# A change to a kernel

A Trainium2 kernel in raw Bass for eight cores. Each change is traced through the code before it is run; then its result is given, and at the end why.

## The inputs

The reference program's inputs, by name, type and shape, before any split over the cores:

~~~text
L0_attn_hidden_states: float32 [8, 512, 128]
L0_attn_Wq: float32 [128, 128]
L0_attn_bq: float32 [128]
L0_attn_Wk: float32 [128, 128]
L0_attn_bk: float32 [128]
L0_attn_Wv: float32 [128, 128]
L0_attn_bv: float32 [128]
L0_attn_Wo: float32 [128, 128]
L0_attn_bo: float32 [128]
L0_attn_dist_emb: float32 [73, 8]
L0_ffn_Win: float32 [128, 64]
L0_ffn_bin_: float32 [64]
L0_ffn_W1: float32 [64, 16]
L0_ffn_b1: float32 [64, 16]
L0_ffn_W2: float32 [64, 16]
L0_ffn_b2: float32 [64]
L0_ffn_Wout: float32 [64, 128]
L0_ffn_bout: float32 [128]
~~~

## The kernel

This version passes the check below. Lines that stand in the diff are not repeated here, as marked.

~~~python
from contextlib import ExitStack
import numpy as np
import concourse.bass as bass
from concourse import mybir
from concourse.bass_utils import run_bass_kernel_spmd
F32 = mybir.dt.float32
F16 = mybir.dt.float16
ALU = mybir.AluOpType
ACT = mybir.ActivationFunctionType
AX_X = mybir.AxisListType.X
NCORES = 8
L, H = 512, 128
NH, D = 16, 8
LEFT, RIGHT = 64, 8
NPOS = LEFT + RIGHT + 1
M, INNER = 64, 16
P = 128
LT = L // P
LN_EPS = 1e-5
SCALE = float(D) ** -0.5
VW = 16
GQ = 16
NPAIR = L // GQ
HG = NH // 2
CH = 64
NCH = L // CH
GC = CH // GQ
BQ = 32
NEXP = NCH * LT
# ... lines 30 to 37 stand in the diff
KW = KL + L
KT0 = RTILE - RBEG
TW = KW - KT0
TL = L - RTILE
YOFF = P + LEFT - J
YL = YOFF + P
YROFF = -J
# ... lines 45 to 58 stand in the diff
AHEAD = 8
ROW, SUMS, TURN, OUT = range(4)
def events():
    ev = [(GC * c + GC - 1 if c in (0, NCH - 1) else GC * c + GC, ROW, c) for c in range(NCH)]
    for lt in range(LT):
        done = AHEAD + 2 * LT * lt + 2 * LT + 1
        ev += [(done + 1, SUMS, lt), (done + 2, TURN, lt), (done + 3, OUT, lt)]
    return sorted(ev)
EVENTS = events()
NSTEP = EVENTS[-1][0] + 1
def ring_slots():
    pair, event, n = {}, {}, 0
    for k in range(NSTEP):
        if k < NPAIR:
            pair[k] = n
            n += 2
        for step, what, i in EVENTS:
            if step == k:
                event[what, i] = n
                n += 1
    return pair, event
PAIR_SLOT, EVENT_SLOT = ring_slots()
def in_band(rt, first, n):
    lt = first // P
    if rt == lt:
        return True
    if rt < lt:
# ... lines 86 to 94 stand in the diff
        def pb(name, shape):
            return ctx.enter_context(nc.psum_tensor(name, shape, F32))
        def sem(name):
            return ctx.enter_context(nc.semaphore(name))
        base = sb("base", [P, LT, H])
        ew = sb("ew", [P, E_END])
# ... lines 101 to 107 stand in the diff
        std = sb("std", [P, LT])
        tmp = sb("tmp", [P, 3, LT])
        rstd = sb("rstd", [P, LT])
# ... lines 111 to 118 stand in the diff
        kl = sb("kl", [P, TW], F16)
        bqc = sb("bqc", [P, NH, NBLK], F16)
# ... lines 121 to 129 stand in the diff
        rden = sb("rden", [P, NH])
        onorm = sb("onorm", [P, NH, D])
        oT = sb("oT", [P, P])
        mcol = sb("mcol", [P, NCH, 2, GC])
        mrow = sb("mrow", [2 * GC, 2, P], F16)
        rows = sb("rows", [P, H])
        s_in = sb("s_in", [P, L // 2])
        relu = sb("relu", [P, INNER, L // 2])
        gT = sb("gT", [P, L // 2])
        ps_a = pb("ps_a", [P, NA, L])
        ps_b = pb("ps_b", [P, 4, L])
        ps_o = pb("ps_o", [P, L])
        ident = ew[:, E_ID:E_ID + P]
# ... lines 143 to 154 stand in the diff
        a_full, a_free, b_full, e_done = sem("a_full"), sem("a_free"), sem("b_full"), sem("e_done")
        p_done, o_free, s_rec = sem("p_done"), sem("o_free"), sem("s_rec")
        r_full, g_mul, g_add, d_out = sem("r_full"), sem("g_mul"), sem("g_add"), sem("d_out")
# ... lines 158 to 195 stand in the diff
                    sp.wait_ge(a_free, EVENT_SLOT[OUT, n] + 1)
                    sp.dma_start(out[n * P:(n + 1) * P], base[:, n]).then_inc(d_out, 16)
# ... lines 198 to 240 stand in the diff
                    nc.gpsimd.tensor_tensor(relu[:, n - 8:n], relu[:, n - 8:n], w2[:, n - 8:n], ALU.mult).then_inc(g_mul, 1)
                pool.wait_ge(g_mul, 2)
                for i in range(NADD):
                    n = INNER >> i + 1
                    if i:
                        pool.wait_ge(g_add, i)
                    nc.gpsimd.tensor_tensor(relu[:, 0:n], relu[:, 0:n], relu[:, n:2 * n], ALU.add).then_inc(g_add, 1)
                pool.wait_ge(g_add, NADD)
                nc.gpsimd.tensor_scalar(gT[:], relu[:, 0], 1.0, col(COL_B2), ALU.mult, ALU.add).then_inc(g_add, 1)
                pool.wait_ge(c_xn, LT)
                pool.wait_ge(c_rows, 1)
                nc.gpsimd.tensor_tensor(base[:], base[:], rows[:].unsqueeze(1).broadcast_to([P, LT, H]), ALU.add).then_inc(c_base, 1)
            @block.tensor
            def _(pe):
                def max_pair(p):
                    n = PAIR_SLOT[p]
# ... lines 257 to 263 stand in the diff
                        if k1 > k0:
                            for s, bank in order:
                                rows64 = slice(64 * s, 64 * s + 64)
                                w = bd[rows64].rearrange("p b h j u -> p (b h j) u")[:, :, p]
                                nc.tensor.matmul(ps_a[:, bank, k0:k1], w, kh[rows64, off + k0:off + k1], start=(k0 == 0), stop=True,
                                                 skip_group_check=True, tile_position=(64 * s, 0))
                    for s, bank in order[::-1]:
                        for b in range(GQ // J):
# ... lines 272 to 280 stand in the diff
                    lt = c * CH // P
                    k0 = RTILE * (rt - 1) if rt > lt else TL + P * rt
                    y0 = YL + P * rt + YROFF if rt > lt else P * rt + YOFF
                    if i >= 2:
# ... lines 285 to 302 stand in the diff
                        pe.wait_ge(o_free, lt)
                    pe.wait_ge(e_done, LT * (2 * lt + 1) + rt + 1)
                    for h in range(NH):
                        m = nc.tensor.matmul(ps_o[32 * (h % 4):32 * (h % 4) + VW, h // 4 * P:(h // 4 + 1) * P], vrow[:, rt, h],
                                             prob[:, lt % 2, rt, :, h], start=(rt == 0 and h < 4), stop=(rt == LT - 1),
                                             skip_group_check=True, tile_position=(0, 32 * (h % 4)))
                    m.then_inc(p_done, 1)
                def event(what, i):
                    n = EVENT_SLOT[what, i]
                    ps = ps_a[:, n % NA]
                    if n >= NA:
                        pe.wait_ge(a_free, n + 1 - NA)
                    if what == ROW:
                        pe.wait_ge(a_free, PAIR_SLOT[GC * i + GC - 1] + 2)
                        m = nc.tensor.transpose(ps[0:2 * GC, 0:P], mcol[:, i].rearrange("p s g -> p (s g)"), ident)
                    if what == SUMS:
                        pe.wait_ge(o_free, i + 1)
                        for qd in range(4):
                            m = nc.tensor.transpose(ps[:, qd * P:(qd + 1) * P], osb[:, qd * P:(qd + 1) * P], ident)
                    if what == TURN:
                        pe.wait_ge(a_free, EVENT_SLOT[SUMS, i] + 1)
                        m = nc.tensor.transpose(ps[:, 0:P], onorm[:].rearrange("p h d -> p (h d)"), ident)
                    if what == OUT:
                        pe.wait_ge(a_free, EVENT_SLOT[TURN, i] + 1)
                        pe.wait_ge(g_add, NADD + 1)
                        nc.tensor.matmul(ps[:, 0:P], oT[:], lw[:, L_WO:L_WO + H], start=True, stop=False)
                        o = L_WOUT + i // 2 * H
                        m = nc.tensor.matmul(ps[:, 0:P], gT[:, i % 2 * P:(i % 2 + 1) * P], lw[:, o:o + H], start=False, stop=True)
                    m.then_inc(a_full, 1)
                pe.wait_ge(d_early, 16)
                for n in range(LT):
                    pe.wait_ge(c_xn, n + 1)
                    nc.tensor.transpose(ps_b[:, n, 0:P], xn[:, n], ident).then_inc(t_full, 1)
# ... lines 336 to 376 stand in the diff
                        values(i // (2 * LT), i % (2 * LT))
                    for step, what, i in EVENTS:
                        if step == k and what != ROW:
                            event(what, i)
            @block.vector
            def _(dve):
                def event(what, i):
                    n = EVENT_SLOT[what, i]
                    ps = ps_a[:, n % NA]
                    dve.wait_ge(a_full, n + 1)
                    if what == ROW:
                        if i >= 2:
                            dve.wait_ge(d_m[i % 2], 16 * GC * (i // 2))
                        nc.vector.tensor_copy(mrow[:, i % 2].rearrange("u (h b j) -> u h b j", h=HG, j=J),
                                              ps[0:2 * GC, 0:P].rearrange("u (b h j) -> u h b j", h=HG, j=J)).then_inc(a_free, 1)
                    if what == SUMS:
                        sums = ps.rearrange("p (h i) -> p h i", h=NH)
                        nc.vector.reciprocal(rden[:], sums[:, :, D]).then_inc(s_rec, 1)
# ... lines 395 to 409 stand in the diff
                for n in range(LT):
                    m = nc.vector.bn_stats(stats[:, n], base[:, n])
                m.then_inc(c_stats, 1)
                dve.wait_ge(c_stats, 1)
                for n in range(LT):
                    m = nc.vector.bn_aggr(mv[:, n], stats[:, n])
                m.then_inc(c_stats, 1)
                dve.wait_ge(c_stats, 2)
                nc.vector.tensor_scalar(var[:], mv[:, :, 1], LN_EPS, None, ALU.add).then_inc(c_var, 1)
                dve.wait_ge(c_var, 2)
                nc.vector.reciprocal(tmp[:, 0], std[:]).then_inc(c_rstd, 1)
                dve.wait_ge(c_rstd, 1)
                nc.vector.scalar_tensor_tensor(out=tmp[:, 1], in0=tmp[:, 0], scalar=-0.5, in1=tmp[:, 0], op0=ALU.mult, op1=ALU.mult).then_inc(c_rstd, 1)
                dve.wait_ge(c_rstd, 2)
                nc.vector.tensor_tensor(tmp[:, 2], tmp[:, 1], var[:], ALU.mult).then_inc(c_rstd, 1)
                dve.wait_ge(c_rstd, 3)
                nc.vector.scalar_tensor_tensor(out=rstd[:], in0=tmp[:, 2], scalar=1.5, in1=tmp[:, 0], op0=ALU.add, op1=ALU.mult).then_inc(c_rstd, 1)
                dve.wait_ge(c_rstd, 4)
                for n in range(LT):
                    nc.vector.tensor_scalar(xn[:, n], base[:, n], mv[:, n, 0:1], rstd[:, n:n + 1], ALU.subtract, ALU.mult).then_inc(c_xn, 1)
                for n in (1, 3):
# ... lines 431 to 461 stand in the diff
                        for i, s in enumerate((1, 0)):
                            dve.wait_ge(a_full, n + i + 1)
                            nc.vector.tensor_reduce(mcol[:, k // GC, s, k % GC:k % GC + 1], ps_a[:, (n + i) % NA], AX_X, ALU.max,
                                                    negate=True).then_inc(a_free, 1)
                    for step, what, i in EVENTS:
                        if step == k:
                            event(what, i)
            @block.scalar
            def _(act):
                act.dma_start(ew[:], early).then_inc(d_early, 16)
                act.wait_ge(d_early, 16)
                nc.scalar.activation(warm[:, 0:1], ew[:, E_ID:E_ID + 1], ACT.Sqrt)
                act.wait_ge(c_var, 1)
                nc.scalar.activation(std[:], var[:], ACT.Sqrt).then_inc(c_var, 1)
# ... lines 476 to 504 stand in the diff
                act.wait_ge(d_late, 16)
                for k in range(INNER):
                    nc.scalar.activation(relu[:, k], s_in[:], ACT.Relu, bias=lw[:, L_B1 + k:L_B1 + k + 1],
                                         scale=lw[:, L_W1 + k:L_W1 + k + 1]).then_inc(r_full, 1)
                def take_sums(lt):
                    act.wait_ge(p_done, LT * (lt + 1))
                    if lt:
                        act.wait_ge(a_free, EVENT_SLOT[SUMS, lt - 1] + 1)
                    nc.scalar.copy(osb[:], ps_o[:]).then_inc(o_free, 1)
                for i in range(NEXP):
                    c, rt = i // LT, i % LT
                    lt = c * CH // P
                    act.wait_ge(b_full, i + 1)
# ... lines 518 to 525 stand in the diff
def lay_out(a):
    def f(name):
# ... lines 528 to 548 stand in the diff
    shapes = (("x", [L, H]), ("early", [P, E_END]), ("late", [P, L_END]), ("toep_raw", [P, YLEN]))
    ins = [nc.dram_tensor(n, s, F32, kind="ExternalInput").ap() for n, s in shapes]
    build(nc, *ins, nc.dram_tensor("out", [L, H], F32, kind="ExternalOutput").ap())
    return nc
def kernel(**inputs):
    hidden = np.asarray(inputs["L0_attn_hidden_states"])
    weights = lay_out(inputs)
    per_core = [{"x": np.ascontiguousarray(hidden[c]), **weights} for c in range(NCORES)]
    r = run_bass_kernel_spmd(build_program(), per_core, core_ids=list(range(NCORES)))
    return np.stack([r.results[c]["out"] for c in range(NCORES)])
~~~

## The check

Each version is built for the chip and then run in the instruction-level simulator with its race detector on. The run must end, and the outputs must be finite and agree with the reference within bounds. A version can fail by a data race, a semaphore race, a deadlock, NaN or inf, wrong values, a read of memory that it has not written, or a refusal by the build. The simulator fills memory that was never written with NaN and refuses most reads of bytes that still belong to an earlier tile.

## Change 1, to the kernel above

~~~diff
--- before.py
+++ after.py
@@ -30,8 +30,8 @@
 J = 4
 NBLK = L // J
 CB = CH // J
-ROWS = 3 * J * D
-U0 = 2 * J * D
+PARTS = 4
+MROW = 3 * 2 * D
 RBEG = GQ + RIGHT
 RTILE = P
 KR, KL = 0, L - RBEG
@@ -45,14 +45,15 @@
 YR = P + J
 YLEN = YL + YR
 E_WQ, E_WK, E_ID, E_COL = 0, H, 2 * H, 3 * H
-COL_BQ, COL_BK, COL_EL, COL_ER, COL_BIN, COL_B2 = range(6)
-NCOL = 6
+COL_BQ, COL_BK, COL_EL, COL_ER, COL_BIN, COL_B2, COL_BV = range(7)
+NCOL = 7
 E_M4 = E_COL + NCOL
 E_M8 = E_M4 + J
-E_END = E_M8 + HG
+E_TL, E_TR, E_LO, E_NLO = (E_M8 + HG + n for n in range(4))
+E_END = E_M8 + HG + 4
 L_WV, L_WO, L_WIN, L_WOUT = 0, H, 2 * H, 2 * H + M
 L_ROW = L_WOUT + 2 * H
-L_W1 = L_ROW + 3 * H
+L_W1 = L_ROW + 2 * H
 L_B1, L_W2 = L_W1 + INNER, L_W1 + 2 * INNER
 L_END = L_W1 + 3 * INNER
 NA = 3
@@ -86,9 +87,8 @@
         return rt * P + P - 1 > first - LEFT
     return rt * P < first + n - 1 + RIGHT
 def build(nc, x, early, late, toep_raw, out):
-    qj_d = [nc.dram_tensor(f"q_blocks_{n}", [J, D, NH, NBLK], F16, kind="Internal").ap() for n in ("hi", "lo")]
-    qn_d = [nc.dram_tensor(f"q_heads_{n}", [4, 4, D, L], F16, kind="Internal").ap() for n in ("hi", "lo")]
-    k_d = [nc.dram_tensor(f"keys_{n}", [4, 32, TW], F16, kind="Internal").ap() for n in ("hi", "lo")]
+    q_d = [nc.dram_tensor(f"q_heads_{n}", [2, 4, 2, D, L], F16, kind="Internal").ap() for n in ("hi", "lo")]
+    k_d = [nc.dram_tensor(f"keys_{n}", [2, 4, 2 * D, TW], F16, kind="Internal").ap() for n in ("hi", "lo")]
     with ExitStack() as ctx:
         def sb(name, shape, dt=F32):
             return ctx.enter_context(nc.sbuf_tensor(name, shape, dt))
@@ -101,7 +101,8 @@
         lw = sb("lw", [P, L_END])
         traw = sb("traw", [P, YLEN])
         toep = sb("toep", [P, YLEN], F16)
-        colc = sb("colc", [P, 3])
+        tlow = sb("tlow", [P, YLEN], F16)
+        colc = sb("colc", [P, 5])
         stats = sb("stats", [P, LT, 6])
         mv = sb("mv", [P, LT, 2])
         var = sb("var", [P, LT])
@@ -111,8 +112,6 @@
         warm = sb("warm", [P, 2])
         xn = sb("xn", [P, LT, H])
         xT = sb("xT", [P, L])
-        qjh = sb("qjh", [P, J, NBLK], F16)
-        qjl = sb("qjl", [P, J, NBLK], F16)
         qnh = sb("qnh", [P, L], F16)
         qnl = sb("qnl", [P, L], F16)
         kh = sb("kh", [P, KW], F16)
@@ -121,9 +120,11 @@
         bq3 = sb("bq3", [P, NBLK, NH, J], F16)
         m4h = sb("m4h", [P, J], F16)
         qbh = sb("qbh", [P, GQ // J, J, NPAIR], F16)
+        qbl = sb("qbl", [P, GQ // J, J, NPAIR], F16)
+        sel = sb("sel", [P, 2, NH, PARTS, D], F16)
         bd = sb("bd", [P, GQ // J, HG, J, NPAIR], F16)
         kst = sb("kst", [P, 4, TW], F16)
-        qbd = sb("qbd", [P, 4, 4, L], F16)
+        qbd = sb("qbd", [P, 4, 2, L], F16)
         vrow = sb("vrow", [P, LT, NH, VW])
         prob = sb("prob", [P, 2, LT, P // BQ, NH, BQ])
         osb = sb("osb", [P, L])
@@ -143,12 +144,13 @@
         def col(n):
             return ew[:, E_COL + n:E_COL + n + 1]
         d_x, d_early, d_late, d_toep = sem("d_x"), sem("d_early"), sem("d_late"), sem("d_toep")
-        d_bqc, d_kst, d_qbd = [sem(f"d_bqc{a}") for a in range(3)], sem("d_kst"), sem("d_qbd")
-        d_qj, d_qn, d_k = ([sem(f"{n}_{x}") for x in ("hi", "lo")] for n in ("d_qj", "d_qn", "d_k"))
+        d_kst, d_qbd = sem("d_kst"), sem("d_qbd")
+        d_q, d_k = ([sem(f"{n}_{x}") for x in ("hi", "lo")] for n in ("d_q", "d_k"))
         c_stats, c_var, c_rstd, c_col, c_xn = sem("c_stats"), sem("c_var"), sem("c_rstd"), sem("c_col"), sem("c_xn")
         t_full, c_xTa, c_xTd = sem("t_full"), sem("c_xTa"), sem("c_xTd")
-        q_full, k_full, v_full, s_full = sem("q_full"), sem("k_full"), sem("v_full"), sem("s_full")
-        c_qh, c_ql, c_kh, c_kl, c_toep, c_toepl = (sem(n) for n in ("c_qh", "c_ql", "c_kh", "c_kl", "c_toep", "c_toepl"))
+        q_full, k_full, v_full, s_full, b_sel = sem("q_full"), sem("k_full"), sem("v_full"), sem("s_full"), sem("b_sel")
+        c_qn, c_qnl, c_qbl, c_kh, c_kl, c_toep, c_toepl = (sem(n) for n in ("c_qn", "c_qnl", "c_qbl", "c_kh", "c_kl", "c_toep", "c_toepl"))
+        c_sel, c_bqc = sem("c_sel"), sem("c_bqc")
         c_v, c_s, c_base, c_rows, c_m4 = sem("c_v"), sem("c_s"), sem("c_base"), sem("c_rows"), sem("c_m4")
         c_qb, c_bd, c_qbd0, c_kst0, c_po = sem("c_qb"), sem("c_bd"), sem("c_qbd0"), sem("c_kst0"), sem("c_po")
         c_bq0, c_bqp = sem("c_bq0"), sem("c_bqp")
@@ -158,38 +160,35 @@
         d_m = [sem("d_m0"), sem("d_m1")]
         NQDMA = 12
         NADD = INNER.bit_length() - 1
-        def store_blocks(eng, x, src):
-            for j in range(J):
-                eng.dma_start(qj_d[x][j].rearrange("d h b -> h d b"), src[:, j]).then_inc(d_qj[x], 16)
-        def load_blocks(eng, a, x):
-            eng.dma_start(bqc[32 * a:32 * a + 32], qj_d[x].rearrange("j d h b -> (j d) h b")).then_inc(d_bqc[a], 16)
         def load_diagonal(eng, a, x):
-            for r in range(4):
-                row = 32 * a + 8 * r
-                eng.dma_start(qbd[row:row + D, :, r], qn_d[x][:, r].rearrange("s d q -> d s q")).then_inc(d_qbd, 16)
+            for g in range(2):
+                for r in range(2):
+                    row = 64 * g + 2 * D * a + D * r
+                    eng.dma_start(qbd[row:row + D, :, r], q_d[x][g, :, r].rearrange("s d q -> d s q")).then_inc(d_qbd, 16)
         def load_keys(eng, a, x):
-            eng.dma_start(kst[32 * a:32 * a + 32], k_d[x].rearrange("s r k -> r s k")).then_inc(d_kst, 16)
+            for g in range(2):
+                row = 64 * g + 2 * D * a
+                eng.dma_start(kst[row:row + 2 * D], k_d[x][g].rearrange("s r k -> r s k")).then_inc(d_kst, 16)
         with nc.Block() as block:
             @block.sync
             def _(sp):
                 sp.dma_start(base[:], x.rearrange("(t p) f -> p t f", p=P)).then_inc(d_x, 16)
                 sp.dma_start(traw[:], toep_raw).then_inc(d_toep, 16)
                 sp.dma_start(lw[:], late).then_inc(d_late, 16)
-                sp.wait_ge(c_qh, 1)
-                store_blocks(sp, 0, qjh)
-                sp.wait_ge(d_qj[0], 16 * J)
-                load_blocks(sp, 2, 0)
-                sp.wait_ge(c_ql, 1)
-                store_blocks(sp, 1, qjl)
-                load_blocks(sp, 0, 0)
-                sp.wait_ge(d_qj[1], 16 * J)
-                load_blocks(sp, 1, 1)
+                sp.wait_ge(c_qn, 1)
+                sp.dma_start(q_d[0].rearrange("g s r d q -> (g s r d) q"), qnh[:]).then_inc(d_q[0], 16)
+                sp.wait_ge(c_qnl, 1)
+                sp.dma_start(q_d[1].rearrange("g s r d q -> (g s r d) q"), qnl[:]).then_inc(d_q[1], 16)
+                sp.wait_ge(d_q[0], 16)
+                sp.wait_ge(c_qbd0, 1)
+                load_diagonal(sp, 0, 0)
+                load_diagonal(sp, 1, 0)
+                sp.wait_ge(d_q[1], 16)
+                load_diagonal(sp, 2, 1)
                 for c in range(NCH):
                     sp.wait_ge(a_free, EVENT_SLOT[ROW, c] + 1)
-                    if c == 0:
-                        sp.wait_ge(c_qbd0, 4)
                     for u in range(GC):
-                        dst = bass.AP(qbd, 96 * 16 * L + CH * c + GQ * u, [[16 * L, 1], [L, NH], [1, GQ]])
+                        dst = bass.AP(qbd, MROW * 8 * L + CH * c + GQ * u, [[64 * 8 * L, 2], [L, HG], [1, GQ]])
                         src = bass.AP(mrow, u * 2 * P + c % 2 * P, [[GC * 2 * P, 2], [GQ, HG], [1, GQ]])
                         sp.dma_start(dst, src).then_inc(d_m[c % 2], 16)
                 for n in range(LT):
@@ -198,43 +197,25 @@
                 sp.wait_ge(d_out, 16 * LT)
             @block.gpsimd
             def _(pool):
-                nc.gpsimd.memset(kst[96:P].rearrange("p s k -> p (s k)"), 1.0).then_inc(c_kst0, 1)
-                pool.wait_ge(c_kst0, 1)
-                for s in range(4):
-                    nc.gpsimd.memset(qbd[:, s].rearrange("p r q -> p (r q)").bitcast(F32), 0.0).then_inc(c_qbd0, 1)
+                ones = float(np.array([0x3C003C00], np.uint32).view(np.float32)[0])
+                nc.gpsimd.memset(kst[:].rearrange("p s k -> p (s k)").bitcast(F32), ones).then_inc(c_kst0, 1)
+                nc.gpsimd.memset(sel[:].rearrange("p x h a d -> p (x h a d)").bitcast(F32), 0.0).then_inc(c_sel, 1)
+                nc.gpsimd.memset(qbd[:].rearrange("p s r q -> p (s r q)").bitcast(F32), 0.0).then_inc(c_qbd0, 1)
                 pool.wait_ge(d_early, 16)
                 nc.gpsimd.tensor_copy(m4h[:], ew[:, E_M4:E_M4 + J]).then_inc(c_m4, 1)
+                pool.wait_ge(c_sel, 1)
+                for x, a in ((0, 0), (0, 1), (1, 2)):
+                    nc.gpsimd.tensor_copy(sel[:, x, :, a], ident.rearrange("p (h d) -> p h d", d=D)).then_inc(c_sel, 1)
                 pool.wait_ge(d_late, 16)
-                nc.gpsimd.tensor_tensor(rows[:], lw[:, L_ROW + H:L_ROW + 2 * H], lw[:, L_ROW + 2 * H:L_ROW + 3 * H], ALU.add).then_inc(c_rows, 1)
-                pool.wait_ge(c_qh, 2)
-                pool.dma_start(qn_d[0].rearrange("s r d q -> (s r d) q"), qnh[:]).then_inc(d_qn[0], 16)
-                pool.wait_ge(d_qn[0], 16)
-                pool.wait_ge(c_qbd0, 4)
-                load_diagonal(pool, 0, 0)
-                load_diagonal(pool, 1, 0)
-                pool.wait_ge(c_ql, 2)
-                pool.dma_start(qn_d[1].rearrange("s r d q -> (s r d) q"), qnl[:]).then_inc(d_qn[1], 16)
-                pool.wait_ge(d_qn[1], 16)
-                load_diagonal(pool, 2, 1)
+                nc.gpsimd.tensor_tensor(rows[:], lw[:, L_ROW:L_ROW + H], lw[:, L_ROW + H:L_ROW + 2 * H], ALU.add).then_inc(c_rows, 1)
                 pool.wait_ge(c_m4, 1)
-                def spread(first, r0, r1):
-                    b = slice(first, first + 8)
-                    shape = [r1 - r0, 8, NH, J]
-                    nc.gpsimd.tensor_tensor(bq3[r0:r1, b], bqc[r0:r1, :, b].rearrange("p h b -> p b h").unsqueeze(3).broadcast_to(shape),
-                                            m4h[r0:r1].unsqueeze(1).unsqueeze(1).broadcast_to(shape), ALU.mult).then_inc(c_bqp, 1)
-                for a in range(3):
-                    pool.wait_ge(d_bqc[a], 16)
-                pool.wait_ge(c_rows, 1)
-                for first in (CB, CB + 8):
-                    spread(first, 0, ROWS)
-                pool.wait_ge(c_bqp, 2)
-                for first in (0, 8):
-                    spread(first, 0, U0)
-                pool.wait_ge(c_bqp, 4)
-                for c in range(2, NCH):
-                    for first in (CB * c, CB * c + 8):
-                        spread(first, 0, ROWS)
-                pool.wait_ge(c_bqp, 2 * NCH)
+                pool.wait_ge(c_bqc, 4)
+                for n in range(1, NCH):
+                    for first in (CB * n, CB * n + 8):
+                        b = slice(first, first + 8)
+                        shape = [P, 8, NH, J]
+                        nc.gpsimd.tensor_tensor(bq3[:, b], bqc[:, :, b].rearrange("p h b -> p b h").unsqueeze(3).broadcast_to(shape),
+                                                m4h[:].unsqueeze(1).unsqueeze(1).broadcast_to(shape), ALU.mult).then_inc(c_bqp, 1)
                 w2 = lw[:, L_W2:L_W2 + INNER].unsqueeze(2).broadcast_to([P, INNER, L // 2])
                 for i, n in enumerate((8, INNER)):
                     pool.wait_ge(r_full, n)
@@ -257,7 +238,7 @@
                     if n + 1 >= NA:
                         pe.wait_ge(a_free, n + 2 - NA)
                     if p % GC == 0 and p > 0:
-                        pe.wait_ge(c_bqp, 2 if p == GC else 4 + 2 * (p // GC - 1))
+                        pe.wait_ge(c_bqp, 2 * (p // GC))
                     c1 = min(L, GQ * p + RBEG)
                     order = ((0, (n + 1) % NA), (1, n % NA))
                     for k0, k1, off in ((0, c1, KL), (c1, L, KR - RBEG)):
@@ -272,9 +253,9 @@
                             q0 = GQ * p + J * b
                             k0 = max(0, q0 - LEFT)
                             y = k0 - q0 + YOFF
-                            m = nc.tensor.matmul(ps_a[32 * b:32 * b + 32, bank, k0:c1], bq3[U0:ROWS, q0 // J, HG * s:HG * s + HG].rearrange("p h j -> p (h j)"),
-                                                 toep[U0:ROWS, y:y + c1 - k0], start=False, stop=True, skip_group_check=True,
-                                                 tile_position=(U0, 32 * b))
+                            m = nc.tensor.matmul(ps_a[32 * b:32 * b + 32, bank, k0:c1], bq3[:, q0 // J, HG * s:HG * s + HG].rearrange("p h j -> p (h j)"),
+                                                 toep[:, y:y + c1 - k0], start=False, stop=True, skip_group_check=True,
+                                                 tile_position=(0, 32 * b))
                         m.then_inc(a_full, 1)
                 def exp_unit(i):
                     c, rt = i // LT, i % LT
@@ -285,18 +266,28 @@
                         pe.wait_ge(e_done, i - 1)
                     if rt == 0:
                         pe.wait_ge(d_m[c % 2], 16 * GC * (c // 2 + 1))
-                    banks = [ps_b[:, 2 * (i % 2) + n].rearrange("p (h q) -> p h q", q=BQ) for n in range(2)]
-                    for s in range(4):
-                        for n in range(2):
-                            q0 = CH * c + BQ * n
-                            m = nc.tensor.matmul(banks[n][:, 4 * s:4 * s + 4], kst[:, s, k0:k0 + P], qbd[:, s, :, q0:q0 + BQ],
-                                                 start=(s == 0), stop=True, skip_group_check=True)
-                    for n in range(2):
-                        for b in range(BQ // J):
-                            q0 = CH * c + BQ * n + J * b
-                            if in_band(rt, q0, J):
-                                m = nc.tensor.matmul(banks[n][:, :, J * b:J * b + J], toep[0:ROWS, y0 - q0:y0 - q0 + P],
-                                                     bq3[0:ROWS, q0 // J], start=False, stop=True, skip_group_check=True)
+                    q0, bank = CH * c, 2 * (i % 2)
+                    blocks = [q for q in range(q0, q0 + CH, J) if in_band(rt, q, J)]
+                    if not blocks:
+                        for s in range(4):
+                            for g in range(2):
+                                rows64 = slice(64 * g, 64 * g + 64)
+                                m = nc.tensor.matmul(ps_b[:, bank + g, 2 * CH * s:2 * CH * (s + 1)].rearrange("p (r q) -> p r q", r=2),
+                                                     kst[rows64, s, k0:k0 + P], qbd[rows64, s, :, q0:q0 + CH],
+                                                     start=(s == 0), stop=True, skip_group_check=True, tile_position=(64 * g, 0))
+                    else:
+                        banks = [ps_b[:, bank + n].rearrange("p (h q) -> p h q", q=BQ) for n in range(2)]
+                        for turn in range(2):
+                            for s in range(4):
+                                for g in range(2):
+                                    n = (g + turn) % 2
+                                    rows64, h = slice(64 * g, 64 * g + 64), 8 * g + 2 * s
+                                    m = nc.tensor.matmul(banks[n][:, h:h + 2], kst[rows64, s, k0:k0 + P], qbd[rows64, s, :, q0 + BQ * n:q0 + BQ * (n + 1)],
+                                                         start=(turn == 0 and s == 0), stop=True, skip_group_check=True, tile_position=(64 * g, 0))
+                            for q in blocks[turn * len(blocks) // 2:(turn + 1) * len(blocks) // 2]:
+                                n, at = (q - q0) // BQ, q % BQ
+                                m = nc.tensor.matmul(banks[n][:, :, at:at + J], toep[:, y0 - q:y0 - q + P], bq3[:, q // J],
+                                                     start=False, stop=True, skip_group_check=True)
                     m.then_inc(b_full, 1)
                 def values(lt, rt):
                     if rt == 0 and lt:
@@ -336,41 +327,55 @@
                 pe.wait_ge(c_xTa, 2)
                 pe.wait_ge(c_xTd, 2)
                 nc.tensor.matmul(ps_a[:, 0], ew[:, E_WQ:E_WQ + H], xT[:], start=True, stop=True).then_inc(q_full, 1)
-                nc.tensor.matmul(ps_a[:, 1], ew[:, E_WK:E_WK + H], xT[:], start=True, stop=True).then_inc(k_full, 1)
+                nc.tensor.matmul(ps_a[:, 2], ew[:, E_WK:E_WK + H], xT[:], start=True, stop=True).then_inc(k_full, 1)
+                pe.wait_ge(c_sel, 4)
+                for x in range(2):
+                    if x:
+                        pe.wait_ge(c_qbl, 1)
+                    else:
+                        pe.wait_ge(c_qb, 1)
+                    for h in range(NH):
+                        for j in range(J):
+                            o = h % 4 * NBLK
+                            m = nc.tensor.matmul(ps_b[32 * j:32 * j + 32, h // 4, o:o + NBLK].rearrange("p (b u) -> p b u", b=GQ // J),
+                                                 sel[:, x, h].rearrange("p a d -> p (a d)"), (qbl if x else qbh)[:, :, j],
+                                                 start=(x == 0 and h % 4 == 0), stop=True, skip_group_check=True, tile_position=(0, 32 * j))
+                m.then_inc(b_sel, 1)
                 pe.wait_ge(d_late, 16)
-                for n in range(LT):
-                    m = nc.tensor.matmul(ps_b[:, 0, n * P:(n + 1) * P], xT[:, n * P:(n + 1) * P], lw[:, L_WV:L_WV + H],
-                                         start=(n == 0), stop=True, skip_group_check=True)
-                m.then_inc(v_full, 1)
+                pe.wait_ge(c_po, 2)
                 for h in range(2):
-                    m = nc.tensor.matmul(ps_b[M * h:M * h + M, 1, 0:L // 2], lw[:, L_WIN:L_WIN + M], xT[:, h * (L // 2):(h + 1) * (L // 2)],
+                    m = nc.tensor.matmul(ps_o[M * h:M * h + M, 0:L // 2], lw[:, L_WIN:L_WIN + M], xT[:, h * (L // 2):(h + 1) * (L // 2)],
                                          start=True, stop=True)
                 m.then_inc(s_full, 1)
                 pe.wait_ge(c_bd, 1)
                 pe.wait_ge(c_kh, 2)
-                pe.wait_ge(c_ql, 2)
-                pe.wait_ge(c_kl, 2)
-                pe.wait_ge(c_toep, 2)
+                pe.wait_ge(c_qbl, 1)
+                pe.wait_ge(c_qnl, 1)
+                pe.wait_ge(c_toepl, 2)
                 pe.wait_ge(c_bq0, 1)
                 for k in range(NSTEP):
+                    if k == 1:
+                        pe.wait_ge(c_bq0, 2)
+                        pe.wait_ge(c_kl, 2)
                     if k < NPAIR:
                         max_pair(k)
+                    if k == 1:
+                        pe.wait_ge(c_bqc, 4)
+                        for n in range(LT):
+                            m = nc.tensor.matmul(ps_b[:, 0, n * P:(n + 1) * P], xT[:, n * P:(n + 1) * P], lw[:, L_WV:L_WV + H],
+                                                 start=(n == 0), stop=True, skip_group_check=True)
+                        m.then_inc(v_full, 1)
                     for step, what, i in EVENTS:
                         if step == k and what == ROW:
                             event(what, i)
                     i = k - AHEAD
                     if i == 0:
-                        pe.wait_ge(d_kst, 16 * 3)
-                        pe.wait_ge(c_kst0, 1)
+                        pe.wait_ge(d_kst, 16 * 6)
                         pe.wait_ge(d_qbd, 16 * NQDMA)
-                        pe.wait_ge(c_toepl, 2)
-                        pe.wait_ge(c_bqp, 4)
                         pe.wait_ge(c_v, 1)
+                        pe.wait_ge(c_po, 1)
                         pe.wait_ge(c_s, 1)
-                        pe.wait_ge(c_po, 1)
                     if 0 <= i < NEXP:
-                        if i % LT == 0 and i > 0:
-                            pe.wait_ge(c_bqp, 4 + 2 * (i // LT - 1))
                         exp_unit(i)
                     i -= LT + 1
                     if 0 <= i < NEXP and i % (2 * LT) < LT:
@@ -395,15 +400,15 @@
                         dve.wait_ge(s_rec, i + 1)
                         nc.vector.tensor_tensor(onorm[:], sums[:, :, 0:D], rden[:].unsqueeze(2).broadcast_to([P, NH, D]), ALU.mult).then_inc(a_free, 1)
                     if what == TURN:
-                        nc.vector.tensor_copy(oT[:], ps[:, 0:P]).then_inc(a_free, 1)
+                        nc.vector.tensor_scalar(oT[:], ps[:, 0:P], col(COL_BV), None, ALU.add).then_inc(a_free, 1)
                     if what == OUT:
                         dve.wait_ge(c_base, 1)
                         nc.vector.tensor_tensor(base[:, i], base[:, i], ps[:, 0:P], ALU.add).then_inc(a_free, 1)
                 nc.vector.memset(vrow[:, :, :, D:VW], 1.0).then_inc(c_po, 1)
                 nc.vector.memset(ps_o[:], 0.0).then_inc(c_po, 1)
                 dve.wait_ge(d_early, 16)
-                nc.vector.tensor_scalar(colc[:, 0:1], col(COL_EL), -1.0, None, ALU.mult).then_inc(c_col, 1)
-                nc.vector.tensor_scalar(colc[:, 1:2], col(COL_ER), -1.0, None, ALU.mult).then_inc(c_col, 1)
+                for n, e in enumerate((E_TL, E_TR)):
+                    nc.vector.tensor_scalar(colc[:, n:n + 1], ew[:, e:e + 1], ew[:, E_NLO:E_NLO + 1], None, ALU.mult).then_inc(c_col, 1)
                 nc.vector.scalar_tensor_tensor(out=colc[:, 2:3], in0=col(COL_ER), scalar=col(COL_EL), in1=col(COL_BK),
                                                op0=ALU.subtract, op1=ALU.add).then_inc(c_col, 1)
                 dve.wait_ge(d_x, 16)
@@ -431,31 +436,33 @@
                     dve.wait_ge(t_full, n + 1)
                     nc.vector.tensor_copy(xT[:, n * P:(n + 1) * P], ps_b[:, n, 0:P]).then_inc(c_xTd, 1)
                 dve.wait_ge(c_toep, 2)
-                for y0, y1, e in ((0, YL, COL_EL), (YL, YLEN, COL_ER)):
-                    nc.vector.scalar_tensor_tensor(out=toep[0:32, y0:y1], in0=traw[0:32, y0:y1], scalar=ew[0:32, E_COL + e:E_COL + e + 1],
-                                                   in1=toep[0:32, y0:y1], op0=ALU.subtract, op1=ALU.subtract).then_inc(c_toepl, 1)
+                for y0, y1, e in ((0, YL, E_TL), (YL, YLEN, E_TR)):
+                    nc.vector.scalar_tensor_tensor(out=toep[:, y0:y1], in0=traw[:, y0:y1], scalar=ew[:, e:e + 1],
+                                                   in1=tlow[:, y0:y1], op0=ALU.subtract, op1=ALU.subtract).then_inc(c_toepl, 1)
                 dve.wait_ge(c_qb, 1)
-                for h in range(HG):
+                for h in range(HG // 2):
+                    nc.vector.tensor_scalar(bd[:, :, h], qbh[:], ew[:, E_M8 + h:E_M8 + h + 1], None, ALU.mult)
+                dve.wait_ge(c_qn, 1)
+                nc.vector.scalar_tensor_tensor(out=qbl[:], in0=ps_a[:, 0].rearrange("p (u b j) -> p b j u", b=GQ // J, j=J), scalar=col(COL_BQ), in1=qbh[:],
+                                               op0=ALU.add, op1=ALU.subtract).then_inc(c_qbl, 1)
+                nc.vector.scalar_tensor_tensor(out=qnl[:], in0=ps_a[:, 0], scalar=col(COL_BQ), in1=qnh[:], op0=ALU.add, op1=ALU.subtract).then_inc(c_qnl, 1)
+                for h in range(HG // 2, HG):
                     m = nc.vector.tensor_scalar(bd[:, :, h], qbh[:], ew[:, E_M8 + h:E_M8 + h + 1], None, ALU.mult)
                 m.then_inc(c_bd, 1)
-                dve.wait_ge(c_qh, 2)
-                nc.vector.scalar_tensor_tensor(out=qjl[:], in0=ps_a[:, 0].rearrange("p (b j) -> p j b", j=J), scalar=col(COL_BQ), in1=qjh[:],
-                                               op0=ALU.add, op1=ALU.subtract).then_inc(c_ql, 1)
-                nc.vector.scalar_tensor_tensor(out=qnl[:], in0=ps_a[:, 0], scalar=col(COL_BQ), in1=qnh[:], op0=ALU.add, op1=ALU.subtract).then_inc(c_ql, 1)
                 dve.wait_ge(c_kh, 2)
-                nc.vector.scalar_tensor_tensor(out=kl[:, 0:TL], in0=ps_a[:, 1, RTILE:L], scalar=colc[:, 2:3], in1=kh[:, KT0:KL],
+                nc.vector.scalar_tensor_tensor(out=kl[:, 0:TL], in0=ps_a[:, 2, RTILE:L], scalar=colc[:, 2:3], in1=kh[:, KT0:KL],
                                                op0=ALU.add, op1=ALU.subtract).then_inc(c_kl, 1)
-                nc.vector.scalar_tensor_tensor(out=kl[:, TL:TW], in0=ps_a[:, 1], scalar=col(COL_BK), in1=kh[:, KL:KW],
+                dve.wait_ge(b_sel, 1)
+                dve.wait_ge(c_m4, 1)
+                for u0, u1 in ((0, 1), (1, GC)):
+                    for u in range(u0, u1):
+                        shape = [P, GQ // J, NH, J]
+                        m = nc.vector.tensor_tensor(bq3[:, u * GQ // J:(u + 1) * GQ // J],
+                                                    ps_b[:].rearrange("p n (h b u) -> p b (n h) u", h=4, b=GQ // J)[:, :, :, u].unsqueeze(3).broadcast_to(shape),
+                                                    m4h[:].unsqueeze(1).unsqueeze(1).broadcast_to(shape), ALU.mult)
+                    m.then_inc(c_bq0, 1)
+                nc.vector.scalar_tensor_tensor(out=kl[:, TL:TW], in0=ps_a[:, 2], scalar=col(COL_BK), in1=kh[:, KL:KW],
                                                op0=ALU.add, op1=ALU.subtract).then_inc(c_kl, 1)
-                dve.wait_ge(d_bqc[2], 16)
-                dve.wait_ge(c_m4, 1)
-                shape = [32, CB, NH, J]
-                nc.vector.tensor_tensor(bq3[U0:ROWS, 0:CB], bqc[U0:ROWS, :, 0:CB].rearrange("p h b -> p b h").unsqueeze(3).broadcast_to(shape),
-                                        m4h[U0:ROWS].unsqueeze(1).unsqueeze(1).broadcast_to(shape), ALU.mult).then_inc(c_bq0, 1)
-                dve.wait_ge(v_full, 1)
-                nc.vector.tensor_tensor(vrow[:, :, :, 0:D], ps_b[:, 0].rearrange("p (n h d) -> p n h d", n=LT, h=NH),
-                                        lw[:, L_ROW:L_ROW + H].unsqueeze(1).broadcast_to([P, LT, H]).rearrange("p n (h d) -> p n h d", h=NH),
-                                        ALU.add).then_inc(c_v, 1)
                 for k in range(NSTEP):
                     if k < NPAIR:
                         n = PAIR_SLOT[k]
@@ -476,29 +483,35 @@
                 nc.scalar.activation(warm[:, 1:2], ew[:, E_ID:E_ID + 1], ACT.Exp)
                 act.wait_ge(d_toep, 16)
                 act.wait_ge(c_col, 2)
-                nc.scalar.activation(toep[:, 0:YL], traw[:, 0:YL], ACT.Identity, bias=colc[:, 0:1], scale=1.0).then_inc(c_toep, 1)
-                nc.scalar.activation(toep[:, YL:YLEN], traw[:, YL:YLEN], ACT.Identity, bias=colc[:, 1:2], scale=1.0).then_inc(c_toep, 1)
+                lo = ew[:, E_LO:E_LO + 1]
+                nc.scalar.activation(tlow[:, 0:YL], traw[:, 0:YL], ACT.Identity, bias=colc[:, 0:1], scale=lo).then_inc(c_toep, 1)
+                nc.scalar.activation(tlow[:, YL:YLEN], traw[:, YL:YLEN], ACT.Identity, bias=colc[:, 1:2], scale=lo).then_inc(c_toep, 1)
                 for n in (0, 2):
                     act.wait_ge(t_full, n + 1)
                     nc.scalar.copy(xT[:, n * P:(n + 1) * P], ps_b[:, n, 0:P]).then_inc(c_xTa, 1)
                 act.wait_ge(q_full, 1)
-                nc.scalar.activation(qjh[:], ps_a[:, 0].rearrange("p (b j) -> p j b", j=J), ACT.Identity, bias=col(COL_BQ), scale=1.0).then_inc(c_qh, 1)
                 nc.scalar.activation(qbh[:], ps_a[:, 0].rearrange("p (u b j) -> p b j u", b=GQ // J, j=J), ACT.Identity, bias=col(COL_BQ),
                                      scale=1.0).then_inc(c_qb, 1)
-                nc.scalar.activation(qnh[:], ps_a[:, 0], ACT.Identity, bias=col(COL_BQ), scale=1.0).then_inc(c_qh, 1)
+                nc.scalar.activation(qnh[:], ps_a[:, 0], ACT.Identity, bias=col(COL_BQ), scale=1.0).then_inc(c_qn, 1)
                 act.wait_ge(k_full, 1)
                 act.wait_ge(c_col, 3)
-                nc.scalar.activation(kh[:, KL:KW], ps_a[:, 1], ACT.Identity, bias=col(COL_BK), scale=1.0).then_inc(c_kh, 1)
-                nc.scalar.activation(kh[:, KR:KL], ps_a[:, 1, RBEG:L], ACT.Identity, bias=colc[:, 2:3], scale=1.0).then_inc(c_kh, 1)
+                nc.scalar.activation(kh[:, KL:KW], ps_a[:, 2], ACT.Identity, bias=col(COL_BK), scale=1.0).then_inc(c_kh, 1)
+                nc.scalar.activation(kh[:, KR:KL], ps_a[:, 2, RBEG:L], ACT.Identity, bias=colc[:, 2:3], scale=1.0).then_inc(c_kh, 1)
                 act.wait_ge(c_kh, 2)
-                act.dma_start(k_d[0].rearrange("s r k -> (s r) k"), kh[:, KT0:KW]).then_inc(d_k[0], 16)
+                act.dma_start(k_d[0].rearrange("g s r k -> (g s r) k"), kh[:, KT0:KW]).then_inc(d_k[0], 16)
                 act.wait_ge(s_full, 1)
-                nc.scalar.activation(s_in[:], ps_b[:, 1, 0:L // 2], ACT.Identity, bias=col(COL_BIN), scale=1.0).then_inc(c_s, 1)
-                act.wait_ge(c_kl, 2)
-                act.dma_start(k_d[1].rearrange("s r k -> (s r) k"), kl[:]).then_inc(d_k[1], 16)
+                nc.scalar.activation(s_in[:], ps_o[:, 0:L // 2], ACT.Identity, bias=col(COL_BIN), scale=1.0).then_inc(c_s, 1)
                 act.wait_ge(d_k[0], 16)
+                act.wait_ge(c_kst0, 1)
                 load_keys(act, 0, 0)
                 load_keys(act, 2, 0)
+                act.wait_ge(c_bq0, 2)
+                for n in range(4):
+                    nc.scalar.copy(bqc[:, 4 * n:4 * n + 4].rearrange("p h (u b) -> p h b u", b=GQ // J), ps_b[:, n].rearrange("p (h b u) -> p h b u", h=4, b=GQ // J)).then_inc(c_bqc, 1)
+                act.wait_ge(c_kl, 2)
+                act.dma_start(k_d[1].rearrange("g s r k -> (g s r) k"), kl[:]).then_inc(d_k[1], 16)
+                act.wait_ge(v_full, 1)
+                nc.scalar.copy(vrow[:, :, :, 0:D], ps_b[:, 0].rearrange("p (n h d) -> p n h d", n=LT, h=NH)).then_inc(c_v, 1)
                 act.wait_ge(d_k[1], 16)
                 load_keys(act, 1, 1)
                 act.wait_ge(c_s, 1)
@@ -518,8 +531,13 @@
                     if lt >= 2:
                         act.wait_ge(p_done, LT * (lt - 2) + rt + 1)
                     q = c % 2 * 2
-                    nc.scalar.activation(prob[:, lt % 2, rt, q:q + 2], ps_b[:, 2 * (i % 2):2 * (i % 2) + 2].rearrange("p n (h q) -> p n h q", q=BQ),
-                                         ACT.Exp, scale=SCALE).then_inc(e_done, 1)
+                    dst = prob[:, lt % 2, rt, q:q + 2]
+                    src = ps_b[:, 2 * (i % 2):2 * (i % 2) + 2].rearrange("p n m -> p (n m)")
+                    if any(in_band(rt, first, J) for first in range(c * CH, c * CH + CH, J)):
+                        dst, src = dst.rearrange("p n h q -> p (n h q)"), src
+                    else:
+                        dst, src = dst.rearrange("p n h q -> p h n q"), src.rearrange("p (h n q) -> p h n q", n=2, q=BQ)
+                    nc.scalar.activation(dst, src, ACT.Exp, scale=SCALE).then_inc(e_done, 1)
                     if i % (2 * LT) == 1 and i > 1:
                         take_sums(i // (2 * LT) - 1)
                 take_sums(LT - 1)
@@ -528,21 +546,25 @@
         return np.asarray(a[name])
     emb = f("L0_attn_dist_emb")
     p = np.arange(P)
+    part = p // D % PARTS
+    low = (part == 1).astype(np.float32)
     early = np.concatenate([
         f("L0_attn_Wq").T, f("L0_attn_Wk").T, np.eye(P, dtype=np.float32),
         f("L0_attn_bq")[:, None], f("L0_attn_bk")[:, None], emb[0][p % D][:, None], emb[NPOS - 1][p % D][:, None],
         f("L0_ffn_bin_")[p % M][:, None], f("L0_ffn_b2")[p % M][:, None],
-        (p[:, None] // D % J == np.arange(J)).astype(np.float32),
-        (p[:, None] // D % HG == np.arange(HG)).astype(np.float32)], axis=1)
+        f("L0_attn_bv")[:, None], (p[:, None] // 32 == np.arange(J)).astype(np.float32),
+        (p[:, None] // D % HG == np.arange(HG)).astype(np.float32),
+        np.where(part < 3, emb[0][p % D], 0)[:, None], np.where(part < 3, emb[NPOS - 1][p % D], 0)[:, None],
+        low[:, None], -low[:, None]], axis=1)
     wout = np.zeros((P, 2, H), np.float32)
     for h in range(2):
         wout[M * h:M * h + M, h] = f("L0_ffn_Wout")
-    rows = [np.broadcast_to(f(n)[None], (P, H)) for n in ("L0_attn_bv", "L0_attn_bo", "L0_ffn_bout")]
+    rows = [np.broadcast_to(f(n)[None], (P, H)) for n in ("L0_attn_bo", "L0_ffn_bout")]
     inner = [np.concatenate([f(n)] * 2, axis=0) for n in ("L0_ffn_W1", "L0_ffn_b1", "L0_ffn_W2")]
     late = np.concatenate([f("L0_attn_Wv").T, f("L0_attn_Wo").T, f("L0_ffn_Win"), wout.reshape(P, 2 * H), *rows, *inner], axis=1)
     y = np.concatenate([np.arange(YL) - YOFF, np.arange(YR) - YROFF])
-    at = np.clip(y[None] - (p // D % J)[:, None], -LEFT, RIGHT) + LEFT
-    raw = emb[at, (p % D)[:, None]]
+    at = np.clip(y[None] - (p // 32)[:, None], -LEFT, RIGHT) + LEFT
+    raw = np.where(part[:, None] < 3, emb[at, (p % D)[:, None]], 0).astype(np.float32)
     return {n: np.ascontiguousarray(v) for n, v in (("early", early), ("late", late), ("toep_raw", raw))}
 def build_program():
     nc = bass.Bass("TRN2", target_bir_lowering=False)
~~~

### Trace

1. The diff, in order.
 - Constants: PARTS 4, MROW 48; COL_BV, E_TL, E_TR, E_LO, E_NLO added; L_ROW shortened to two rows.
 - DRAM: `qj_d`, `qn_d` become `q_d` [2,4,2,D,L]; `k_d` becomes [2,4,16,TW].
 - SBUF: `tlow`, `qbl`, `sel` added; `qjh`, `qjl` go; `qbd` halves.
 - Semaphores: c_qn, c_qnl, c_qbl, c_sel, c_bqc, b_sel, d_q are new.
 - sync: query stores, diagonal loads, max rows.
 - gpsimd: three memsets, `sel`, spreads for chunks 1 to 7.
 - tensor: full-row band term in `max_pair`; `exp_unit` in two row tiles; K in ps_a bank 2; selection matmuls in ps_b; s in ps_o; V at k=1.
 - vector: `toep` from `tlow`, `qbl`, `qnl`, `bq3` chunk 0, bias in TURN.
 - scalar: `tlow`, `bqc`, `vrow`, two exp layouts.
 - host: new early columns and Toeplitz rows.

2. Host columns. Early concatenates 3·128, seven columns, 4, 8, then TL, TR, low, -low; E_END = E_M8+8+4 agrees. Late has two rows, bo and bout, which the gpsimd add reads at L_ROW and L_ROW+H. The indices match.

3. Does `toep` hold the right parts? With p//8%4 = 1, `tlow` = fp16(traw − T), otherwise 0·traw + 0 = 0. Then `toep` = (traw − T) − tlow: high in part 0, residue in part 1, high in part 2, zero in part 3. Vector waits c_toep 2 before reading `tlow`, and scalar waits c_col 2 and d_toep. PE waits `c_toepl, 2`. The row offset j is p//32, as in the new m4.

4. Selection matmuls. `sel[:, x, :, a]` takes the identity for (0,0), (0,1), (1,2), so partition 32j+8a+d of the output is q[8h+d] at position j of a block: high, high, low, zero. These pair with step 3's parts as high·high, high·low, low·high. c_sel reaches 1 by memset and 4 after three copies; gpsimd waits 1, PE waits 4. Bits: start at x=0 and h%4==0, once per quadrant and bank, for columns 0:128; the other heads find clear bits and overwrite. x=1 adds. Column tiles touch disjoint quadrants, which the Trainium skill's PSUM page allows in one bank. The earlier transposes in ps_b were copied out before c_xTa 2 and c_xTd 2.

5. `bq3` chunk 0. Columns of a bank are (h b u) with sizes 4, 4, 32; head stride 128, bank stride 512 = 4·128, so "(n h)" is one stride. u=0 writes blocks 0..3 and gives c_bq0 1; u=1..3 write 4..15 and give 2. The operand is one PSUM input plus `m4h` in SBUF, so the limit of one PSUM tensor holds. Partition plus three free dims fit.

6. Do scalar and vector meet in a ps_b bank? `act.wait_ge(c_bq0, 2)` puts the `bqc` copies after all vector reads. PE puts V in bank 0 only after `c_bqc, 4`. Scalar reads V after v_full, and unit 0 waits `c_v, 1`. Unit 1 uses banks 2 and 3, covered by the same c_bqc wait. No overlap is left.

7. ps_a. Q is in bank 0: scalar reads qbh and qnh, vector waits c_qn before qbl and qnl, so the two never read it together. K is in bank 2: scalar's reads end at c_kh 2, vector's at c_kl 2. Pair 0 uses slots 0 and 1, banks 0 and 1, after c_qbl, c_qnl, c_bd. Vector may still read bank 2 then. Pair 1 has slots 2 and 3, banks 2 and 0, and k==1 waits c_kl 2 first; a_free ≥ 1 for bank 0. Closed.

8. ps_o. Vector memsets it (c_po 2), PE writes s in columns 0:256, scalar reads after s_full, and PE waits c_s 1 before unit 0, hence before `values`. The unused rows 16..31 of each quadrant now hold finite s data where zeros stood. `osb` carries them into the SUMS transpose, where they become columns 16..31 of a head's 32; only 0:D and D are read. Harmless. `values` restarts each quadrant at h<4.

9. A cycle? PE's b_sel needs qbl, which needs c_qn, which needs q_full. s_full stands behind b_sel on PE and adds c_po and d_late. Scalar then waits d_k[0], c_kst0 and c_bq0 2; vector gives c_bq0 after b_sel and c_m4. PE at k=1 waits c_bq0 2, c_kl 2 (vector, before its loop), then c_bqc 4 (scalar). v_full follows, then scalar's d_k[1]. Pair 1's a_free comes from vector's loop, already entered. gpsimd waits c_bqc 4 and PE waits c_bqp 2 at p=4. No cycle.

10. Removed exp waits on c_bqp. Unit i at step k=i+8 needs chunk k//4−2; PE has waited 2·(k//4) at p=4, 8, …, 28. At k=8 chunk 0 is needed and 4 was waited; at k=36 chunk 7, with 14 waited at p=28. All 14 spreads are counted (7 chunks by 2). Covered.

11. Keys and diagonal. Row 64g+16a+8r+d in both. Keys: a=0 and 2 high, 1 low; queries: 0 and 1 high, 2 low. `load_keys` issues 2 DMAs three times, so 16·6; `load_diagonal` 4 three times, so NQDMA 12. Rows 48..63 of `kst` stay ones (0x3C003C00 is two fp16 ones; 4·896 elements is even). `qbd` rows 49..63 stay zero. The max DMA starts at row 48, steps 64 rows in dim 0, 8 heads at stride L: 48 and 112. The source steps GC rows, matching s·GC+g. Memsets are waited on by c_qbd0 and c_kst0.

12. `exp_unit`, no band (c=0, rt=2). g writes bank+g; head 8g+2s+r lands at 64·(2s+r)+q. The exp reads "(h n q)" over both banks, into "p h n q". Right. Row tiles 0 and 64 write separate banks.

13. `exp_unit`, band. Does a different row tile reach a bank too early? Turn 0 sends g to bank g; turn 1 swaps. Between them come band matmuls, if the first half is not empty. Counts: rt==lt gives 16 blocks; rt=lt−1 in the first chunk gives first < rt·128+191, so 16; rt=lt+1 gives first > rt·128−11, so 2 (−8, −4). Halves are 8+8 or 1+1, never empty. A full-row matmul thus stands between the tiles of the two turns. The PSUM page forbids concurrent writes of different row tiles of one tiling mode into one bank; a full-row matmul needs every row group.

14. Bits in that case. Each bank is started once, by g=n at turn 0, s=0. Band matmuls of turn 0 touch all 16 heads: written columns add, clear ones overwrite and set. Turn 1 then adds on those and overwrites the rest. The two-block case puts q=56 in bank 1, already started. Sums are complete, and the exp's flat copy fits (n h q). Its condition repeats the same `in_band` range.

15. Value bias: probabilities are divided by their sum before TURN, so adding bv per (h d) partition equals adding it to V. `vrow` ones precede through c_po.

16. New stores: q_d from qnh after c_qn and from qnl after c_qnl, loads after d_q 16. `k_d` after c_kh 2 and c_kl 2. Space shrinks through `qbd`.

17. Weighing: no fault remains. The riskiest new access is the swap of row tiles between banks in the second turn, closed by `blocks[turn * len(blocks) // 2:(turn + 1) * len(blocks) // 2]` being non-empty at 2 and 16 blocks. The forecast is that the version passes.

Verdict before the run: it passes the check (chance of passing: 82 in 100).

### Result

The version failed with a data race.

~~~text
PsumBankConflict: PSUM bank conflict (core 0): PE WRITE(ps_b) and the earlier PE WRITE(ps_b) both use PSUM bank 4, partitions 0-31, and nothing orders them: the earlier instruction is PE instruction #258 and engine PE is only synchronized with PE instructions through #237. PSUM collision: two Tensor Engine matmuls from different row tiles (stationary operands at SBUF partitions 64 and 0, tiling mode 64x128) write the same PSUM bank quadrant (partitions 0-127 and 0-127) without ordering. The PE array runs different row tiles of one tiling mode concurrently; on trn2 this is NRT error 1004 (PSUM_COLLISION) at 4 or more fp32 columns per matmul and silently wrong sums at 1-2 columns.
Prior Instruction I-463 :  PE Matmult out=[dt.float32@ps_b_set+960:[[2048, 128], [1, 64]]] in=[dt.float16@qbd_set+265248:[[4096, 64], [512, 2], [1, 32]], dt.float16@kst_set+232448:[[3584, 64], [1, 128]]] start_tensor_calc=False stop_tensor_calc=True tile_size=(64, 128) tile_position=(64, 0) 
Current Instruction I-472 :  PE Matmult out=[dt.float32@ps_b_set+512:[[2048, 128], [1, 64]]] in=[dt.float16@qbd_set+32:[[4096, 64], [512, 2], [1, 32]], dt.float16@kst_set+384:[[3584, 64], [1, 128]]] start_tensor_calc=False stop_tensor_calc=True tile_size=(64, 128) tile_position=(0, 0) 
~~~

## Trying a fix

The message names two TensorE writes to ps_b bank 1 (PSUM bank 4, after ps_a's three banks), with nothing ordering them. Offset 960 is 512 + 64·7: turn 0, s=3, g=1, row tile 64, I-463. Offset 512 with qbd+32 is turn 1, s=0, g=0, row tile 0, I-472. The unit has 16 blocks. The eight band matmuls between, I-464 to I-471, take q below 32 and write bank 0. The change's `n = (g + turn) % 2` swaps banks; step 13 wrongly took the full-row matmuls for ordering. A repair that keeps the row tiles and the swap needs a completion wait or an explicit drain before turn 1. Separating the groups by bank would break the band matmul, which spans all 16 heads. In `max_pair` each row tile keeps its own bank and a_free orders reuse; the unbanded branch never swaps.

~~~diff
--- before.py
+++ after.py
@@ -151,5 +151,5 @@
         q_full, k_full, v_full, s_full, b_sel = sem("q_full"), sem("k_full"), sem("v_full"), sem("s_full"), sem("b_sel")
         c_qn, c_qnl, c_qbl, c_kh, c_kl, c_toep, c_toepl = (sem(n) for n in ("c_qn", "c_qnl", "c_qbl", "c_kh", "c_kl", "c_toep", "c_toepl"))
-        c_sel, c_bqc = sem("c_sel"), sem("c_bqc")
+        c_sel, c_bqc, b_turn = sem("c_sel"), sem("c_bqc"), sem("b_turn")
         c_v, c_s, c_base, c_rows, c_m4 = sem("c_v"), sem("c_s"), sem("c_base"), sem("c_rows"), sem("c_m4")
         c_qb, c_bd, c_qbd0, c_kst0, c_po = sem("c_qb"), sem("c_bd"), sem("c_qbd0"), sem("c_kst0"), sem("c_po")
@@ -258,4 +258,5 @@
                                                  tile_position=(0, 32 * b))
                         m.then_inc(a_full, 1)
+                turns = []
                 def exp_unit(i):
                     c, rt = i // LT, i % LT
@@ -279,4 +280,8 @@
                         banks = [ps_b[:, bank + n].rearrange("p (h q) -> p h q", q=BQ) for n in range(2)]
                         for turn in range(2):
+                            if turn:
+                                turns.append(i)
+                                m.then_inc(b_turn, 1)
+                                pe.wait_ge(b_turn, len(turns))
                             for s in range(4):
                                 for g in range(2):
~~~

At turn 1, `m` is the last band matmul of turn 0, since neither half of `blocks` is empty. Its increment covers the earlier matmuls, which complete in program order, so both swapped banks are ordered. One count per banded unit matches `len(turns)`, and each increment follows the previous wait, so no semaphore race or cycle arises. The last matmul of turn 1 still carries b_full. One semaphore is added. What remains is a fault later in the run that the first one hid. Chance of passing: 86 in 100.

The patched version passed the check.

The run confirms that one completion wait per banded unit orders the two turns; on a chip the patched version was not run. The patch cures the fault and keeps row tiles and swap. It gives up overlap between the turns and orders a little more than needed: the increment could ride on the last key matmul of turn 0, so that the wait need not cover the band matmuls.

## Why change 1 failed

The deciding rule stands in the message and on the Trainium skill's PSUM page: different row tiles may not write one bank at once, and software must order them.

Before the change `exp_unit` set no `tile_position`: its key matmuls used all 128 rows and its band matmuls `toep[0:ROWS]`, 96 rows from row 0, so within that function no bank passed between row tiles.

The failing version was not run on a chip either, so whether the full-row matmuls would happen to keep the two row tiles apart there is not shown; neither the detector nor the page counts them as an ordering.

The trace in hindsight. Step 13 found the right place and closed it wrongly: "A full-row matmul thus stands between the tiles of the two turns", "a full-row matmul needs every row group". Such matmuls do stand between the turns; the false step is the inference that an intervening matmul on all rows is an ordering. The PSUM page quotes that "it's up to software to ensure synchronization between them", and the branch had no wait between turns until the patched version. In the reported unit the intervening matmuls do not even write the bank in question. Both were visible before the run.

Step 17 repeated the error by calling non-empty halves the closing line. The block counts of 16 and 2 in step 13 are right; the patched version relies on them only so that `m` is a band matmul when the increment is attached.

To carry over. When a change splits a matmul into row tiles, list which row tile writes each quadrant of each PSUM bank over time. Wherever one passes to a different row tile of the same tiling mode, require that the later write is ordered after the completion of the earlier one, by a wait or an explicit drain on PE, or through the engine that reads the bank in between. Do not count intervening full-row matmuls as that ordering.
